# A change to a kernel

A Trainium2 kernel in raw Bass. Each change is traced through the code before it is run; then its result is given, and at the end why.

## The inputs

From the reference program:

~~~python
kernel_name = 'mk_perceiver_d1_seqx_r2_73cd9f'
~~~

The reference program's inputs, by name, type and shape:

~~~text
x: float32 [64, 32, 512]
ctx_1024: float32 [64, 257, 512]
mask_BxS2_if0: int32 [64, 257]
L0_xattn_Wk: float32 [512, 512]
L0_xattn_bk: float32 [512]
L0_xattn_Wv: float32 [512, 512]
L0_xattn_bv: float32 [512]
L0_xattn_Wq: float32 [512, 512]
L0_xattn_bq: float32 [512]
L0_xattn_Woff: float32 [80, 512]
L0_xattn_boff: float32 [80]
L0_xattn_Wo: float32 [512, 512]
L0_xattn_bo: float32 [512]
L0_attn_Wq: float32 [512, 512]
L0_attn_Wk: float32 [512, 512]
L0_attn_Wv: float32 [512, 512]
L0_attn_Wlr: float32 [512, 32]
L0_attn_Wo: float32 [512, 512]
L0_attn_conv_q: float32 [512, 4]
L0_attn_conv_k: float32 [512, 4]
L0_attn_conv_v: float32 [512, 4]
L0_attn_W_in_init: float32 [1, 4, 16, 32]
L0_attn_W_out_init: float32 [1, 4, 16, 32]
L0_ffn_gate_w: float32 [8, 512]
L0_ffn_expert_w: float32 [8, 512, 512]
~~~

## The kernel

This version passes the check below. Parts that the changes do not touch are left out, as marked.

~~~python
from contextlib import ExitStack
import numpy as np
import concourse.bass as bass
from concourse import mybir
F32 = mybir.dt.float32
I32 = mybir.dt.int32
ALU = mybir.AluOpType
ACT = mybir.ActivationFunctionType
AX = mybir.AxisListType.X
P = 128
B, L, D = 64, 32, 512
M = 257
H, HD = 16, 32
NK = 5
KC = D // P
HQ = P // HD
BG = 8
NG = B // BG
GT = BG * L
TT = GT // P
C = 16
DI = 4
E = 8
TAIL, HEAD = 8, 36
W = TAIL + HEAD
PAIRS = BG // 2
TILES = B * L // P
SLOTS = (B * L + E * (P - 1)) // P
# ... lines 29 to 32 left out
CI, CNEG, CBM, CHM, CCA, CMC = 0, P, 2 * P, 3 * P, 4 * P, 5 * P
# ... lines 34 to 38 left out
CIOTA = CTRI + P
CROW = CIOTA + P
# ... lines 41 to 63 left out
class Count:
    def __init__(self, sem, per=1, base=None):
        self.sem, self.per = sem, per
        self.base = (32 if per == 16 else per + 1) if base is None else base
    def at(self, i, j):
        return i * self.per + j + self.base
class Round:
    def __init__(self, i, p):
# ... lines 72 to 84 stand in the diff
    def link(self, instruction):
        self.n += 1
        instruction.then_inc(self.count.sem, 1)
        self.eng.wait_ge(self.count.sem, self.count.at(self.i, self.n))
        if self.settle:
            self.settle(self.eng)
    def close(self):
        assert self.n == self.count.per, (self.n, self.count.per)
def bc(ap, axis, n):
    shape = list(ap.shape)
    return ap.unsqueeze(axis).broadcast_to(shape[:axis] + [n] + shape[axis:])
# ... lines 96 to 98 left out
def layer_norm(nc, m, chain, x, h, stats, mv, rstd, var, std, tiles):
# ... lines 100 to 103 left out
        last = nc.vector.bn_aggr(mv[:, t, :], stats[:, t, :])
    last.then_inc(var.sem, 1)
    chain.eng.wait_ge(std.sem, std.at(chain.i, 1))
    chain.link(nc.vector.reciprocal(rstd[:, 0:tiles], rstd[:, 0:tiles]))
    last = None
    for t in range(tiles):
        last = nc.vector.tensor_scalar(h[:, t, :], x[:, t, :], mv[:, t, 0:1], rstd[:, t:t + 1],
                                       ALU.subtract, ALU.mult)
    return last
LN_LINKS = TT + 1
class Ring:
    def __init__(self, m, name, banks, plan):
        self.ps = m.ps(name, [P, banks, 512])
        self.names = [n for n, _ in plan]
        self.reader = dict(plan)
        self.banks = banks
        assert len(self.reader) == len(plan)
        self.filled = m.count(f"{name}_filled", len(plan))
        self.read = {e: m.count(f"{name}_read_{e}", sum(r == e for _, r in plan)) for e in sorted(set(self.reader.values()))}
        for c in self.read.values():
            assert c.base >= c.per
    def bank(self, name, parts=None):
        ps = self.ps[:, self.names.index(name) % self.banks, :]
        return ps if parts is None else ps.rearrange("p (g n) -> p g n", g=parts)
    def full(self, i, name):
        return self.filled.sem, self.filled.at(i, self.names.index(name) + 1)
# ... lines 130 to 135 stand in the diff
            return self.used(i, self.names[n - self.banks])
        last = max(x for x in range(len(self.names)) if x % self.banks == n)
        sem, value = self.used(i, self.names[last])
        return sem, value - self.read[self.reader[self.names[last]]].per
class Mem:
# ... lines 141 to 143 left out
    def sb(self, name, shape, dt=F32):
        return self.ctx.enter_context(self.nc.sbuf_tensor(f"{self.tag}_{name}", shape, dt))
    def ps(self, name, shape, dt=F32):
        return self.ctx.enter_context(self.nc.psum_tensor(f"{self.tag}_psum_{name}", shape, dt))
    def count(self, name, per=1, base=None):
        self.counts.append(Count(self.ctx.enter_context(self.nc.semaphore(f"{self.tag}_sem_{name}")), per, base))
        return self.counts[-1]
    def start(self, eng):
        for c in self.counts:
            if c.base:
                eng.sem_inc(c.sem, c.base)
    def settle(self, eng):
        if self.passed is None:
            self.passed = self.ctx.enter_context(self.nc.semaphore(f"{self.tag}_sem_passed"))
        eng.sem_inc(self.passed, 1)
def project_phase(nc, a, k):
    with ExitStack() as ctx:
# ... lines 161 to 164 left out
        QT = [m.sb(f"QT{p}", [P, KC, GT]) for p in range(2)]
# ... lines 166 to 182 left out
        link, olink = m.count("link", LN_LINKS), m.count("olink")
# ... lines 184 to 188 left out
        def _(sp):
            def load(t):
                sp.wait_ge(h_done.sem, h_done.at(t.r - 1, 0))
                sp.dma_start(xs[t.p][:], a["x_tok"][bass.ds(t.r, 1)].rearrange("o t p d -> (o p) t d")).then_inc(x_in[t.p].sem, 16)
# ... lines 193 to 205 left out
        def _(pool):
            m.start(pool)
        @block.vector
        def _(dve):
            def norm(t):
# ... lines 211 to 213 left out
                layer_norm(nc, m, chain, xs[t.p], h, stats, mv, rstd, var, std, TT).then_inc(h_done.sem, 1)
# ... lines 215 to 225 left out
            def group(t, last):
                if not last:
                    norm(t.next())
                offsets(t, Chain(dve, olink, t.r))
# ... lines 230 to 241 left out
            for j, full in enumerate((n_, rn)):
                pairs = bc(length_all[:, j, :], 2, NK).rearrange("p (u v) k -> p u v k", v=2)
# ... lines 244 to 247 left out
            ix, t0, t1 = k["ix"].rearrange("p u g v k -> p u g (v k)"), wide[0][:], wide[1][:]
# ... lines 249 to 251 left out
            ix, t0, t1, n_, rn = (v.rearrange(flat) for v in (ix, t0, t1, n_, rn))
# ... lines 253 to 273 left out
        def _(pe):
            def transposes(t):
                pe.wait_ge(h_done.sem, h_done.at(t.r, 1))
                pe.wait_ge(hT_done.sem, hT_done.at(t.r, 0))
                for j in range(TT):
                    for c in range(KC):
                        last = nc.tensor.transpose(ps_t[:, j, c * P:(c + 1) * P], h[:, j, c * P:(c + 1) * P], k["ident"])
                last.then_inc(tr_done.sem, 1)
            def group(t, last):
# ... lines 283 to 286 left out
                for e in range(KC):
                    for c in range(KC):
                        mm = nc.tensor.matmul(ps_q[:, e, :], Wq[:, c, e * P:(e + 1) * P], hT[t.p][:, c, :],
# ... lines 290 to 293 left out
                for j in range(TT):
                    for c in range(KC):
                        mm = nc.tensor.matmul(ps_o[:, j, :], QT[t.p][:, c, j * P:(j + 1) * P], Woff[:, c, :],
# ... lines 297 to 308 left out
        def _(act):
            def turned(t):
                act_deviation(nc, act, t.r, mv, rstd[:], var, std)
                act.wait_ge(tr_done.sem, tr_done.at(t.r, 1))
                act.wait_ge(q_done.sem, q_done.at(t.r - 1, 0))
                for j in range(TT):
                    nc.scalar.activation(hT[t.p][:, :, j * P:(j + 1) * P], ps_t[:, j, :].rearrange("p (c n) -> p c n", c=KC),
                                         ACT.Copy).then_inc(hT_done.sem, 1)
            def group(t, last):
# ... lines 318 to 341 left out
        self.top, self.tot = m.sb("top", [P, nu]), m.sb("tot", [P, nu])
# ... lines 343 to 371 left out
def attend_window_phase(nc, a, k):
    U = 2 * KC
    with ExitStack() as ctx:
# ... lines 375 to 379 left out
        KT, V = [m.sb(f"K{p}", [P, KC, BG, W]) for p in two], [m.sb(f"V{p}", [P, PAIRS, D]) for p in two]
# ... lines 381 to 383 left out
        ps_kv, ps_s = m.ps("kv", [P, 2, 512]), m.ps("s", [P, 2, 512])
        ps_at, ps_av = m.ps("at", [P, KC, P]), m.ps("av", [P, 2, KC, P])
# ... lines 386 to 397 left out
        av_ps.base = 2 * PAIRS + 1
        link, xlink = m.count("link", 3), m.count("xlink", 2)
# ... lines 400 to 403 left out
            def load(t, last):
                sp.wait_ge(cw_done.sem, cw_done.at(t.r, 0))
                sp.dma_start(craw[:], a["ctx"][bass.ds(t.r, 1), :, :, 0:W * BG].rearrange("o p c w -> (o p) c w")).then_inc(c_in.sem, 16)
                sp.wait_ge(s_ps.sem, s_ps.at(t.r - 1, 0))
                for hq in range(HQ):
                    rows = slice(hq * HD, (hq + 1) * HD)
                    sp.dma_start(Qblk[t.p][rows, :, :, hq * L:(hq + 1) * L],
                                 a["q_scr"][bass.ds(t.r, 1), rows].rearrange("o p k (b q) -> (o p) k b q", q=L)
                                 ).then_inc(q_in[t.p].sem, 16)
# ... lines 413 to 545 left out
        def _(act):
# ... lines 547 to 560 left out
            def group(t, last):
                n = t.next()
                for j in range(PAIRS):
# ... lines 564 to 576 left out
                    for hq in range(HQ):
                        rows = slice(hq * HD, (hq + 1) * HD)
                        mm = nc.scalar.activation(
# ... lines 580 to 598 left out
def attend_all_phase(nc, a, k):
    MT = [(0, P), (P, P), (2 * P, M - 2 * P)]
    with ExitStack() as ctx:
# ... lines 602 to 604 left out
        KT, V = m.sb("K", [P, KC, M]), m.sb("V", [P, len(MT), D])
# ... lines 606 to 615 left out
        link, plink = m.count("link", KC * ip.DVE_LINKS), m.count("plink", HQ)
        block = ctx.enter_context(nc.Block())
        @block.sync
        def _(sp):
            with sp.Fori(0, NG) as i:
# ... lines 621 to 624 left out
                sp.dma_start(a["c_scr"][bass.ds(i, 1)].rearrange("o p k t -> (o p) k t"), cT[:]).then_inc(c_out.sem, 16)
            sp.wait_ge(c_out.sem, c_out.at(NG, 0))
        @block.gpsimd
        def _(pool):
# ... lines 629 to 631 left out
            with pool.Fori(0, NG) as i:
                pool.wait_ge(q_in.sem, q_in.at(i, 16))
                m.settle(pool)
                with pool.Fori(0, PAIRS) as u:
                    for v in range(2):
# ... lines 637 to 640 left out
                        for hq in range(HQ):
                            rows = slice(hq * HD, hq * HD + HD)
                            steps.link(nc.gpsimd.tensor_copy(Qblk[rows, :, hq * L:(hq + 1) * L],
                                                             Q[rows, :, bass.ds(u * 2 * L + v * L, L)]))
                        pool.sem_inc(qb_done.sem, 1)
# ... lines 646 to 651 left out
        def _(dve):
# ... lines 653 to 668 left out
        def _(pe):
# ... lines 670 to 701 left out
        def _(act):
            with act.Fori(0, NG) as i:
                act.wait_ge(c_in.sem, c_in.at(i, 16))
                act.wait_ge(c_out.sem, c_out.at(i, 0))
                with act.Fori(0, BG) as b:
# ... lines 707 to 715 left out
                    for g in range(KC):
# ... lines 717 to 726 left out
                        act.wait_ge(av_ps.sem, av_ps.at(r, g + 1))
                        for hq in range(HQ):
                            rows = slice(hq * HD, (hq + 1) * HD)
                            last = nc.scalar.activation(cT[rows, g, :].rearrange("p (q b) -> p q b", b=BG)[:, :, bass.ds(b, 1)],
                                                        ps_av[rows, hq * L:(hq + 1) * L].unsqueeze(2),
# ... lines 732 to 747 stand in the diff
        cT, xs = m.sb("cT", [P, KC, GT]), m.sb("x", [P, TT, D])
        x1 = [m.sb(f"x1{p}", [P, TT, D]) for p in range(2)]
        h, x2 = m.sb("h", [P, TT, D]), m.sb("x2", [P, TT, D])
        stats, mv, rstd = m.sb("st", [P, TT, 6]), m.sb("mv", [P, TT, 2]), m.sb("rs", [P, TT])
        hT, hx = m.sb("hT", [P, KC, GT]), m.sb("hx", [P, KC, P])
        f = [{n: m.sb(f"{n}T{p}", [P, KC, GT]) for n in "qkv"} for p in range(2)]
# ... lines 754 to 763 stand in the diff
        win, wout, wrow = m.sb("win", [P, KC, P]), m.sb("wout", [P, KC, P]), m.sb("wrow", [P, KC, P])
        grad = m.sb("grad", [P, 2, 512])
        at, atT = m.sb("at", [P, 2, KC, P]), m.sb("atT", [P, 2, KC, P])
        atop, asum = m.sb("atop", [P, S2]), m.sb("asum", [P, S2])
        w = k["weights"]
        Wo, Wp, Wo2, Wlr = w["xWo"], {n: w[f"aW{n}"] for n in "qkv"}, w["aWo"], w["aWlr"]
# ... lines 770 to 773 left out
        head, causal = const[:, CHM:CHM + P], const[:, CCA:CCA + P]
        c_in, x_in, x_out = m.count("c_in", 16), m.count("x_in", 16), m.count("x_out", 16)
        setup = m.count("setup")
        x1_done, h_done, var, std = m.count("x1"), m.count("h"), m.count("var"), m.count("std")
        hT_done, hx_done = m.count("hT"), m.count("hx")
        base_done, conv_done = m.count("base", 3 * KC), m.count("conv", 3 * KC)
        z_done, za, ze, zp, zl, lr_done = (m.count(n) for n in ("z", "za", "ze", "zp", "zl", "lrd"))
        flink, clink, rlink = m.count("flink", LN_LINKS + 1), m.count("clink", 3 * KC * 2), m.count("rlink")
# ... lines 782 to 788 stand in the diff
        def _(sp):
            def load(t):
# ... lines 791 to 808 stand in the diff
                for c in range(KC):
# ... lines 810 to 815 stand in the diff
            for buf in (win0, wout0, wrow0):
                last = nc.vector.memset(buf[:], 0.0)
            st.link(last)
            for hq in range(HQ):
                rows, cols = slice(hq * HD, (hq + 1) * HD), slice(hq * HD, (hq + 1) * HD)
                for dst, src in ((win0, wi), (wout0, wt)):
                    nc.vector.tensor_copy(dst[rows, :, cols].rearrange("p g (b d) -> p g b d", b=BG), bc(src[rows], 2, BG))
                last = nc.vector.tensor_copy(wrow0[rows, :, cols], wr[rows])
            st.link(last)
            st.link(nc.vector.tensor_scalar_add(wsum[:], conv[:, :, :, 3], 1.0))
            nc.vector.memset(top[:], 0.0).then_inc(setup.sem, 1)
# ... lines 827 to 832 stand in the diff
                dve.wait_ge(*front.used(i, "y1"))
                ch.link(nc.vector.tensor_tensor(x[:], x[:], bc(bo[:], 1, TT), ALU.add))
                dve.sem_inc(x1_done.sem, 1)
                layer_norm(nc, m, ch, x, h, stats, mv, rstd, var, std, TT).then_inc(h_done.sem, 1)
                ch.close()
            def convolve(t, fills):
                for fill in fills:
# ... lines 840 to 844 left out
                    for s_ in (1, 2, 3):
                        tap = nc.vector.scalar_tensor_tensor(
                            y[:, s_ * BG:], front.bank(fill)[:, 0:GT - s_ * BG], conv[:, n, b, 3 - s_:4 - s_],
                            y[:, s_ * BG:], ALU.mult, ALU.add)
                        if s_ < 3:
                            ch.link(tap)
                    tap.then_inc(front.read["dve"].sem, 1)
# ... lines 852 to 885 stand in the diff
                by = tot[:].rearrange("p j (h b) -> p (j h) b", b=BG)
                ch.link(nc.vector.tensor_tensor(by, by, bc(own, 1, 2 * H), ALU.mult))
                rate = lrs[t.p][:, c, :].rearrange("p (h j) -> p h j", j=2)[:, :, 1]
                k_by = tot[:, 0, :].rearrange("p (h b) -> p h b", b=BG)
                ch.link(nc.vector.tensor_tensor(k_by, k_by, bc(rate, 2, BG), ALU.mult))
                nc.vector.tensor_tensor(rows, rows, bc(flat, 2, DI), ALU.mult).then_inc(p_done.sem, 1)
            def causal_products(i, c):
                for h_ in range(HQ):
                    n = f"qk{c}{h_}"
                    dve.wait_ge(*back.full(i, n))
                    nc.vector.tensor_tensor(qk[:, h_], back.bank(n, KC), bc(causal, 1, KC),
                                            ALU.mult).then_inc(back.read["dve"].sem, 1)
                dve.wait_ge(*back.used(i, f"qk{c}{HQ - 1}"))
                dve.sem_inc(qk_done.sem, 1)
            def add_own_heads(i, ch, fill, j, old, new):
                dve.wait_ge(*back.full(i, fill))
                g4 = grad[:, j, :].rearrange("p (g n) -> p g n", g=KC)
                nc.vector.tensor_tensor(g4, back.bank(fill, KC), bc(head, 1, KC), ALU.mult).then_inc(back.read["dve"].sem, 1)
                dve.wait_ge(*back.used(i, fill))
                return nc.vector.tensor_tensor(new[:], old[:], g4, ALU.add)
            def masked(i, fill, j):
                dve.wait_ge(*back.full(i, fill))
                nc.vector.tensor_tensor(at[:, j], back.bank(fill, KC), bc(neg, 1, KC), ALU.add).then_inc(back.read["dve"].sem, 1)
            def maxima(i, ch, it):
                dve.wait_ge(*back.used(i, f"so{it}"))
                ch.link(nc.vector.tensor_reduce(atop[:], at[:].rearrange("p j g n -> p (j g) n"), AX, ALU.max))
                nc.vector.tensor_scalar(atop[:], atop[:], -ATT_SCALE, None, ALU.mult).then_inc(s_done.sem, 1)
            def normalise(t, ch, it):
                dve.wait_ge(a_done.sem, a_done.at(t.r, it + 1))
                ch.link(nc.vector.reciprocal(asum[:], asum[:]))
                for j in range(2):
                    part = asum[:, j * KC:(j + 1) * KC]
                    mm = nc.vector.tensor_tensor(part, part, lrf[t.p][:, :, 1 - j], ALU.mult)
                ch.link(mm)
                by = at[:].rearrange("p j g n -> p (j g) n")
                nc.vector.tensor_tensor(by, by, bc(asum[:], 2, P), ALU.mult).then_inc(n_done.sem, 1)
# ... lines 922 to 971 stand in the diff
            def blocks(i, ring, fill, parts, pairs):
                pe.wait_ge(*ring.free(i, fill))
                out = ring.bank(fill, parts)
                for g, (lhsT, rhs) in enumerate(pairs):
                    last = nc.tensor.matmul(out[:, g, :], lhsT, rhs, start=True, stop=True)
                last.then_inc(ring.filled.sem, 1)
            def transposes(i, ring, fill, parts):
                pe.wait_ge(*ring.free(i, fill))
                out = ring.bank(fill, len(parts))
                for g, x in enumerate(parts):
                    last = nc.tensor.transpose(out[:, g, :], x, k["ident"])
                last.then_inc(ring.filled.sem, 1)
            def deep(i, ring, fill, n, lhsT, rhs):
                pe.wait_ge(*ring.free(i, fill))
                for c in range(KC):
                    last = nc.tensor.matmul(ring.bank(fill)[:, 0:n], lhsT(c), rhs(c), start=(c == 0), stop=(c == KC - 1))
                last.then_inc(ring.filled.sem, 1)
            def ahead(t, *fills):
                i = t.r
                for fill in fills:
# ... lines 992 to 1004 left out
                    else:
                        pe.wait_ge(*front.free(i, "lr"))
                        pe.wait_ge(hx_done.sem, hx_done.at(i, 1))
                        for part in range(3):
                            for c in range(KC):
                                tokens = hx[:, c, :] if part == 2 else hT[:, c, part * P:(part + 1) * P]
# ... lines 1011 to 1031 stand in the diff
                go = (lambda *fills: None) if last else (lambda *fills: ahead(n, *fills))
                pe.wait_ge(conv_done.sem, conv_done.at(i, 3 * KC))
                blocks(i, back, "sk0", KC, [(key[:, g, halves[0]], win0[:, g, :]) for g in by_g])
                blocks(i, back, "sq0", KC, [(q[:, g, halves[0]], win0[:, g, :]) for g in by_g])
# ... lines 1036 to 1060 stand in the diff
                        go("k0", "k1")
                        pe.wait_ge(w_done.sem, w_done.at(i, 2))
# ... lines 1063 to 1086 stand in the diff
            def take(i, fill, dst, parts=KC):
                act.wait_ge(*back.full(i, fill))
                nc.scalar.activation(dst, back.bank(fill, parts), ACT.Copy).then_inc(back.read["act"].sem, 1)
            def deviation(t):
                act_deviation(nc, act, t.r, mv, rstd[:], var, std)
            def turned(t):
                for j in range(TT):
                    act.wait_ge(*front.full(t.r, f"t{j}"))
                    nc.scalar.activation(hT[:, :, j * P:(j + 1) * P], front.bank(f"t{j}", KC), ACT.Copy).then_inc(front.read["act"].sem, 1)
                act.wait_ge(*front.used(t.r, "t1"))
                act.sem_inc(hT_done.sem, 1)
            def base(t, *fills):
                for fill in fills:
# ... lines 1100 to 1160 stand in the diff
    while step < n:
        nc.vector.tensor_copy(dst[:, 0:step], src[:, 0:step])
        chain.link(nc.vector.tensor_tensor(dst[:, step:n], src[:, step:n], src[:, 0:n - step], ALU.add))
        src, dst, step = dst, src, 2 * step
    return src
# ... lines 1166 to 1169 left out
def experts_phase(nc, a, k):
    with ExitStack() as ctx:
        m = Mem(nc, ctx, "ex")
        const = k["const"]
        order, before = const[:, CORD:CORD + E], const[:, CTRI:CTRI + P]
        number, rows = const[:, CIOTA:CIOTA + P], const[:, CROW:CROW + TILES]
# ... lines 1176 to 1210 left out
        def _(sp):
            def load(t):
                sp.wait_ge(h_done.sem, h_done.at(t.r - 1, 0))
                sp.dma_start(xs[t.p][:], a["x2_scr"][bass.ds(t.r, 1)].rearrange("o p t d -> (o p) t d")).then_inc(x_in[t.p].sem, 16)
# ... lines 1215 to 1220 left out
        def _(pool):
# ... lines 1222 to 1225 left out
            def index(t, buf, n):
                nc.gpsimd.tensor_copy(buf[:], row[:, bass.ds(t.r, 1)]).then_inc(index_done[n].sem, 1)
# ... lines 1228 to 1253 left out
        def _(dve):
            def norm(t):
                dve.wait_ge(x_in[t.p].sem, x_in[t.p].at(t.i, 16))
                dve.wait_ge(*turn.full(t.r - 2, "t1"))
                layer_norm(nc, m, Chain(dve, nlink, t.r), xs[t.p], h[t.p], stats, mv, rstd, var, std, TT).then_inc(h_done.sem, 1)
            def group(t, last):
                if not last:
                    norm(t.next())
                dve.wait_ge(*gate.full(t.r, "g"))
                nc.vector.tensor_copy(scores[:, bass.ds(t.r * TT, TT), :], gate.bank("g")[:, 0:TT * E].rearrange("p (t e) -> p t e", t=TT)
                                      ).then_inc(gate.read["dve"].sem, 1)
# ... lines 1265 to 1281 left out
            end = running_sum(nc, step, ends, E)
# ... lines 1283 to 1330 left out
        def _(pe):
            def turned(t):
                pe.wait_ge(h_done.sem, h_done.at(t.r, 1))
                for j in range(TT):
                    pe.wait_ge(*turn.free(t.r, f"t{j}"))
                    for c in range(KC):
                        last = nc.tensor.transpose(turn.bank(f"t{j}", KC)[:, c, :], h[t.p][:, j, c * P:(c + 1) * P], k["ident"])
                    last.then_inc(turn.filled.sem, 1)
            def group(t, last):
                pe.wait_ge(*turn.used(t.r, "t1"))
                pe.wait_ge(*gate.free(t.r, "g"))
                for j in range(TT):
                    for c in range(KC):
                        mm = nc.tensor.matmul(gate.bank("g")[:, j * E:(j + 1) * E], hT[:, j, c, :], Wg[:, c, :], start=(c == 0), stop=(c == KC - 1))
                mm.then_inc(gate.filled.sem, 1)
                if not last:
                    turned(t.next())
# ... lines 1348 to 1380 left out
            def turned(t):
                act_deviation(nc, act, t.r, mv, rstd[:], var, std)
                act.wait_ge(*gate.full(t.r - 1, "g"))
                for j in range(TT):
                    act.wait_ge(*turn.full(t.r, f"t{j}"))
                    nc.scalar.activation(hT[:, j], turn.bank(f"t{j}", KC), ACT.Copy).then_inc(turn.read["act"].sem, 1)
# ... lines 1387 to 1452 left out
~~~

## The check

Each version is built for the chip and then run in the instruction-level simulator with its race detector on. The run must end, and the outputs must be finite and agree with the reference within bounds. A version can fail by a data race, a semaphore race, a deadlock, NaN or inf, wrong values, a read of memory that it has not written, or a refusal by the build. The simulator fills memory that was never written with NaN and refuses most reads of bytes that still belong to an earlier tile.

## Change 1, to the kernel above

~~~diff
--- before.py
+++ after.py
@@ -72,13 +72,16 @@
         self.i, self.p, self.r = i, p, 2 * i + p
     def next(self):
         return Round(self.i + self.p, 1 - self.p)
+    def prev(self):
+        return Round(self.i + self.p - 1, 1 - self.p)
 def rounds(eng, n, emit, start=0):
-    pairs = (n - 1) // 2
-    with eng.Fori(start // 2, pairs) as i:
-        emit(Round(i, 0), False)
-        emit(Round(i, 1), False)
-    for p in range(n - 2 * pairs):
-        emit(Round(pairs, p), 2 * pairs + p == n - 1)
+    first, p = start // 2, start % 2
+    pairs = (n - start - 1) // 2
+    with eng.Fori(first, first + pairs) as i:
+        emit(Round(i, p), False)
+        emit(Round(i, p).next(), False)
+    for r in range(start + 2 * pairs, n):
+        emit(Round(r // 2, r % 2), r == n - 1)
 class Chain:
     def __init__(self, eng, count, i, settle=None):
         self.eng, self.count, self.i, self.n, self.settle = eng, count, i, 0, settle
@@ -130,6 +133,12 @@
     def used(self, i, name):
         n, e = self.names.index(name), self.reader[name]
         return self.read[e].sem, self.read[e].at(i, sum(self.reader[x] == e for x in self.names[:n + 1]))
+    def skip(self, pe, i, *names):
+        for name in names:
+            pe.wait_ge(*self.free(i, name))
+            pe.sem_inc(self.filled.sem, 1)
+    def skip_reads(self, eng, engine, *names):
+        eng.sem_inc(self.read[engine].sem, sum(self.reader[n] == engine for n in names))
     def free(self, i, name):
         n = self.names.index(name)
         if n >= self.banks:
@@ -732,16 +741,20 @@
                                                         ACT.Copy)
                         last.then_inc(av_cp.sem, 1)
 FRONT = ([("y0", "dve"), ("y1", "dve"), ("t0", "act"), ("t1", "act")]
-         + [(f"{n}{e}", "dve") for n in "qkv" for e in range(KC)] + [("lr", "dve")])
+         + [(f"q{e}", "dve") for e in range(KC)] + [("lr", "dve")] + [(f"{n}{e}", "dve") for n in "kv" for e in range(KC)])
 LINKS = 2 * (2 + 4) + 2 * 4
-BACK = ([("sk0", "dve"), ("sq0", "dve"), ("vt0", "act"), ("kt0", "act"), ("si0", "dve"), ("khT0", "act"), ("qhT0", "act"),
-         ("up", "dve")] + [(f"qk0{h}", "dve") for h in range(HQ)]
+BEGIN = [("sk0", "dve"), ("sq0", "dve"), ("vt0", "act"), ("kt0", "act"), ("si0", "dve")]
+END = [("khT1", "act"), ("qhT1", "act")] + [(f"qk1{h}", "dve") for h in range(HQ)] + [("o1", "act")]
+TURN = [("khT0", "act"), ("qhT0", "act")]
+LEAVE = [("z0", "dve"), ("z1", "dve")]
+BACK = (BEGIN + END + TURN + LEAVE + [("up", "dve")] + [(f"qk0{h}", "dve") for h in range(HQ)]
         + [("so0", "dve"), ("ti0", "act"), ("to0", "act"), ("o0", "act"), ("gi0", "dve"), ("go0", "dve"),
            ("si1", "dve"), ("so1", "dve"), ("ti1", "act"), ("to1", "act"), ("gi1", "dve"), ("go1", "dve"),
-           ("sk1", "dve"), ("sq1", "dve"), ("vt1", "act"), ("wo", "act"), ("khT1", "act"), ("qhT1", "act")]
-        + [(f"qk1{h}", "dve") for h in range(HQ)] + [("o1", "act"), ("z0", "dve"), ("z1", "dve")])
+           ("sk1", "dve"), ("sq1", "dve"), ("vt1", "act"), ("wo", "act")])
+BEGIN, END, TURN, LEAVE = ([n for n, _ in part] for part in (BEGIN, END, TURN, LEAVE))
 def fast_phase(nc, a, k):
     S2 = 2 * KC
+    FIRST, LAST, AFTER = (Round(r // 2, r % 2) for r in (0, NG - 1, NG))
     with ExitStack() as ctx:
         m = Mem(nc, ctx, "fw")
         front, back = Ring(m, "front", 4, FRONT), Ring(m, "back", 4, BACK)
@@ -754,10 +767,10 @@
         lr = m.sb("lr", [P, 3, 2 * H])
         lrs = [m.sb(f"lrs{p}", [P, 3, 2 * H]) for p in range(2)]
         lrf = [m.sb(f"lrf{p}", [P, KC, 2]) for p in range(2)]
-        vt, kt = m.sb("vt", [P, KC, P]), m.sb("kt", [P, KC, P])
-        e, top, tot = m.sb("e", [P, 2, 512]), m.sb("top", [P, 2, P]), m.sb("tot", [P, 2, P])
-        kh, qh = e[:, 0, :], e[:, 1, :]
-        khT, qhT = m.sb("khT", [P, KC, P]), m.sb("qhT", [P, KC, P])
+        chunks = range(L // C)
+        vt, kt = [m.sb(f"vt{c}", [P, KC, P]) for c in chunks], m.sb("kt", [P, KC, P])
+        e, top, tot = [m.sb(f"e{c}", [P, 2, 512]) for c in chunks], m.sb("top", [P, 2, P]), m.sb("tot", [P, 2, P])
+        khT, qhT = ([m.sb(f"{n}{c}", [P, KC, P]) for c in chunks] for n in ("khT", "qhT"))
         qk = m.sb("qk", [P, HQ, KC, P])
         oT = m.sb("oT", [P, KC, GT])
         win0, wout0, wrow0 = m.sb("win0", [P, KC, P]), m.sb("wout0", [P, KC, P]), m.sb("wrow0", [P, KC, P])
@@ -782,7 +795,7 @@
         d_done, e_done, p_done = m.count("d", 2), m.count("e", 2), m.count("p", 2)
         qk_done = m.count("qkd", 2)
         s_done, a_done, n_done, w_done = m.count("s", 2), m.count("a", 2), m.count("n", 2), m.count("w", 3)
-        x2_done = m.count("x2")
+        x2_done, kept = m.count("x2"), m.count("kept")
         link, slink = m.count("link", LINKS), m.count("slink", 3)
         block = ctx.enter_context(nc.Block())
         @block.sync
@@ -791,18 +804,22 @@
                 sp.wait_ge(x1_done.sem, x1_done.at(t.r, 0))
                 sp.dma_start(cT[:], a["c_scr"][bass.ds(t.r, 1)].rearrange("o p k t -> (o p) k t")).then_inc(c_in.sem, 16)
                 sp.dma_start(xs[:], a["x_lb"][bass.ds(t.r, 1)].rearrange("o p t d -> (o p) t d")).then_inc(x_in.sem, 16)
+            def store(t):
+                sp.wait_ge(x2_done.sem, x2_done.at(t.r, 1))
+                sp.dma_start(a["x2_scr"][bass.ds(t.r, 1)].rearrange("o p t d -> (o p) t d"), x2[:]).then_inc(x_out.sem, 16)
             def group(t, last):
                 if not last:
                     load(t.next())
-                sp.wait_ge(x2_done.sem, x2_done.at(t.r, 1))
-                sp.dma_start(a["x2_scr"][bass.ds(t.r, 1)].rearrange("o p t d -> (o p) t d"), x2[:]).then_inc(x_out.sem, 16)
-            load(Round(0, 0))
-            rounds(sp, NG, group)
+                store(t.prev())
+            load(FIRST)
+            load(FIRST.next())
+            rounds(sp, NG, group, 1)
+            store(LAST)
             sp.wait_ge(x_out.sem, x_out.at(NG, 0))
         @block.gpsimd
         def _(pool):
             m.start(pool)
-            with pool.Fori(0, NG) as i:
+            def first_tokens(i):
                 pool.wait_ge(hT_done.sem, hT_done.at(i, 1))
                 pool.wait_ge(*front.full(i, "y0"))
                 m.settle(pool)
@@ -810,6 +827,19 @@
                     src = bc(bc(hT[:, c, 0:BG], 1, HQ), 3, DI)
                     last = nc.gpsimd.tensor_copy(hx[:, c, :].rearrange("p (h b d) -> p h b d", h=HQ, b=BG), src)
                 last.then_inc(hx_done.sem, 1)
+            def keep(t):
+                pool.wait_ge(x1_done.sem, x1_done.at(t.r, 1))
+                pool.wait_ge(x_out.sem, x_out.at(t.r, 0))
+                m.settle(pool)
+                nc.gpsimd.tensor_copy(x2[:], x1[t.p][:]).then_inc(kept.sem, 1)
+            def group(t, last):
+                keep(t.prev())
+                if not last:
+                    first_tokens(t.next().r)
+            first_tokens(0)
+            first_tokens(1)
+            rounds(pool, NG, group, 1)
+            keep(LAST)
         @block.vector
         def _(dve):
             st = Chain(dve, slink, 0)
@@ -827,6 +857,7 @@
             def enter(t):
                 ch, x, i = Chain(dve, flink, t.r), x1[t.p], t.r
                 dve.wait_ge(x_in.sem, x_in.at(i, 16))
+                dve.wait_ge(kept.sem, kept.at(i - 2, 1))
                 for j in range(TT):
                     dve.wait_ge(*front.full(i, f"y{j}"))
                     nc.vector.tensor_tensor(x[:, j, :], front.bank(f"y{j}"), xs[:, j, :], ALU.add).then_inc(front.read["dve"].sem, 1)
@@ -852,34 +883,36 @@
                     if fill == "v3":
                         dve.wait_ge(*front.used(t.r, fill))
                         dve.sem_inc(conv_done.sem, 3 * KC)
-            def rates(t):
-                i, out = t.r, lrs[t.p]
-                dve.wait_ge(*front.full(i, "lr"))
+            def rates_in(t):
+                dve.wait_ge(*front.full(t.r, "lr"))
                 nc.vector.tensor_scalar(lr[:], front.bank("lr")[:, 0:6 * H].rearrange("p (c n) -> p c n", c=3), 0.001, None,
                                         ALU.add).then_inc(z_done.sem, 1)
-                dve.wait_ge(ze.sem, ze.at(i, 1))
-                nc.vector.tensor_scalar_add(out[:], out[:], 1.0).then_inc(zp.sem, 1)
-                dve.wait_ge(zl.sem, zl.at(i, 1))
-                Chain(dve, rlink, i).link(nc.vector.scalar_tensor_tensor(out[:], lr[:], 0.0, out[:], ALU.max, ALU.add))
+                dve.wait_ge(z_done.sem, z_done.at(t.r, 1))
+                dve.sem_inc(front.read["dve"].sem, 1)
+            def rates_add(t):
+                dve.wait_ge(ze.sem, ze.at(t.r, 1))
+                nc.vector.tensor_scalar_add(lrs[t.p][:], lrs[t.p][:], 1.0).then_inc(zp.sem, 1)
+            def rates_out(t):
+                out = lrs[t.p]
+                dve.wait_ge(zl.sem, zl.at(t.r, 1))
+                Chain(dve, rlink, t.r).link(nc.vector.scalar_tensor_tensor(out[:], lr[:], 0.0, out[:], ALU.max, ALU.add))
                 for hq in range(HQ):
                     rows = slice(hq * HD, (hq + 1) * HD)
                     src = out[rows, 2, :].rearrange("p (g h j) -> p g h j", g=KC, h=HQ)[:, :, hq, :]
                     copy = nc.vector.tensor_copy(lrf[t.p][rows], src)
                 copy.then_inc(lr_done.sem, 1)
-                dve.wait_ge(lr_done.sem, lr_done.at(i, 1))
-                dve.sem_inc(front.read["dve"].sem, 1)
             def exponents(i, ch, c):
                 for j, n in enumerate((f"sk{c}", f"sq{c}")):
                     dve.wait_ge(*back.full(i, n))
                     s = back.bank(n).rearrange("p (n d) -> p n d", d=DI)
                     ch.link(nc.vector.tensor_reduce(top[:, j, :], s, AX, ALU.max))
-                    nc.vector.tensor_tensor(e[:, j, :].rearrange("p (n d) -> p n d", d=DI), s, bc(top[:, j, :], 2, DI),
+                    nc.vector.tensor_tensor(e[c][:, j, :].rearrange("p (n d) -> p n d", d=DI), s, bc(top[:, j, :], 2, DI),
                                             ALU.subtract).then_inc(back.read["dve"].sem, 1)
                 dve.wait_ge(*back.used(i, f"sq{c}"))
                 dve.sem_inc(d_done.sem, 1)
             def weights(t, ch, c):
                 dve.wait_ge(e_done.sem, e_done.at(t.r, c + 1))
-                rows = e[:].rearrange("p j (n d) -> p (j n) d", d=DI)
+                rows = e[c][:].rearrange("p j (n d) -> p (j n) d", d=DI)
                 flat = tot[:].rearrange("p j n -> p (j n)")
                 ch.link(nc.vector.tensor_reduce(flat, rows, AX, ALU.add))
                 ch.link(nc.vector.reciprocal(flat, flat))
@@ -922,50 +955,65 @@
             def step_weights(i, ch, it):
                 ch.link(add_own_heads(i, ch, f"gi{it}", 0, wout, wout))
                 add_own_heads(i, ch, f"go{it}", 1, win0 if it == 0 else win, win).then_inc(w_done.sem, 1)
-            def leave(t):
-                dve.wait_ge(x_out.sem, x_out.at(t.r, 0))
+            def leave(t, i):
+                dve.wait_ge(kept.sem, kept.at(t.r, 1))
                 for j in range(TT):
-                    dve.wait_ge(*back.full(t.r, f"z{j}"))
-                    nc.vector.tensor_tensor(x2[:, j, :], back.bank(f"z{j}"), x1[t.p][:, j, :], ALU.add).then_inc(back.read["dve"].sem, 1)
-                dve.wait_ge(*back.used(t.r, "z1"))
+                    dve.wait_ge(*back.full(i, f"z{j}"))
+                    nc.vector.tensor_tensor(x2[:, j, :], back.bank(f"z{j}"), x2[:, j, :], ALU.add).then_inc(back.read["dve"].sem, 1)
+                dve.wait_ge(*back.used(i, "z1"))
                 dve.sem_inc(x2_done.sem, 1)
-            def group(t, last):
+            def group(t, last, has_prev=True):
                 n, i = t.next(), t.r
                 ch = Chain(dve, link, i)
                 ahead = (lambda *fills: None) if last else (lambda *fills: convolve(n, fills))
                 exponents(i, ch, 0)
                 masked(i, "si0", 0)
+                dve.wait_ge(lr_done.sem, lr_done.at(i, 1))
                 weights(t, ch, 0)
+                if has_prev:
+                    causal_products(i, 1)
+                else:
+                    back.skip_reads(dve, "dve", *END, *LEAVE)
                 if not last:
                     enter(n)
+                if has_prev:
+                    leave(t.prev(), i)
                 add_own_heads(i, ch, "up", 0, wout0, wout).then_inc(w_done.sem, 1)
                 causal_products(i, 0)
                 masked(i, "so0", 1)
                 maxima(i, ch, 0)
                 normalise(t, ch, 0)
                 ahead("q0", "q1", "q2", "q3")
+                if not last:
+                    rates_in(n)
                 step_weights(i, ch, 0)
                 masked(i, "si1", 0)
                 masked(i, "so1", 1)
                 maxima(i, ch, 1)
                 ahead("k0", "k1")
+                if not last:
+                    rates_add(n)
                 normalise(t, ch, 1)
                 ahead("k2", "k3", "v0", "v1")
                 step_weights(i, ch, 1)
+                ahead("v2")
+                if not last:
+                    rates_out(n)
                 exponents(i, ch, 1)
-                ahead("v2")
+                ahead("v3")
                 weights(t, ch, 1)
-                ahead("v3")
-                causal_products(i, 1)
-                if not last:
-                    rates(n)
-                leave(t)
                 ch.close()
-            first = Round(0, 0)
-            enter(first)
-            convolve(first, [x for x, _ in FRONT if x[0] in "qkv"])
-            rates(first)
-            rounds(dve, NG, group)
+            enter(FIRST)
+            convolve(FIRST, ["q0", "q1", "q2", "q3"])
+            rates_in(FIRST)
+            rates_add(FIRST)
+            convolve(FIRST, [f"{n}{e_}" for n in "kv" for e_ in range(KC)])
+            rates_out(FIRST)
+            group(FIRST, False, False)
+            rounds(dve, NG, group, 1)
+            back.skip_reads(dve, "dve", *BEGIN)
+            causal_products(NG, 1)
+            leave(LAST, NG)
         @block.tensor
         def _(pe):
             pe.wait_ge(setup.sem, setup.at(0, 1))
@@ -1011,21 +1059,30 @@
                                 mm = nc.tensor.matmul(front.bank("lr")[:, part * 2 * H:(part + 1) * 2 * H], tokens, Wlr[:, c, :],
                                                       start=(c == 0), stop=(c == KC - 1))
                         mm.then_inc(front.filled.sem, 1)
+            def turned_softmax(t, i, c):
+                pe.wait_ge(p_done.sem, p_done.at(t.r, c + 1))
+                transposes(i, back, f"khT{c}", [e[c][:, 0, g * P:(g + 1) * P] for g in range(KC)])
+                transposes(i, back, f"qhT{c}", [e[c][:, 1, g * P:(g + 1) * P] for g in range(KC)])
             def causal(i, c):
+                pe.wait_ge(*back.used(i, f"qhT{c}"))
                 for h_ in range(HQ):
                     r = slice(h_ * HD, (h_ + 1) * HD)
-                    blocks(i, back, f"qk{c}{h_}", KC, [(khT[r, g, :], qhT[r, g, :]) for g in range(KC)])
-            def output(i, c):
+                    blocks(i, back, f"qk{c}{h_}", KC, [(khT[c][r, g, :], qhT[c][r, g, :]) for g in range(KC)])
+            def output(t, i, c):
                 pe.wait_ge(*back.free(i, f"o{c}"))
-                pe.wait_ge(qk_done.sem, qk_done.at(i, c + 1))
+                pe.wait_ge(qk_done.sem, qk_done.at(t.r, c + 1))
                 out, w_row = back.bank(f"o{c}", KC), wrow if c else wrow0
                 for g in range(KC):
-                    nc.tensor.matmul(out[:, g, :], w_row[:, g, :], qhT[:, g, :], start=True, stop=False)
+                    nc.tensor.matmul(out[:, g, :], w_row[:, g, :], qhT[c][:, g, :], start=True, stop=False)
                     for h_ in range(HQ):
                         r = slice(h_ * HD, (h_ + 1) * HD)
-                        mm = nc.tensor.matmul(out[r, g, :], vt[:, g, r], qk[:, h_, g, :], start=False, stop=True)
+                        mm = nc.tensor.matmul(out[r, g, :], vt[c][:, g, r], qk[:, h_, g, :], start=False, stop=True)
                 mm.then_inc(back.filled.sem, 1)
-            def group(t, last):
+            def project(i):
+                pe.wait_ge(*back.used(i, "o1"))
+                for j in range(TT):
+                    deep(i, back, f"z{j}", D, lambda c: oT[:, c, j * P:(j + 1) * P], lambda c: Wo2[:, c, :])
+            def group(t, last, has_prev=True):
                 n, i = t.next(), t.r
                 q, key, v = (f[t.p][x] for x in "qkv")
                 by_g, halves = range(KC), [slice(0, P), slice(P, 2 * P)]
@@ -1036,25 +1093,34 @@
                 transposes(i, back, "vt0", [v[:, g, halves[0]] for g in by_g])
                 transposes(i, back, "kt0", [key[:, g, halves[0]] for g in by_g])
                 blocks(i, back, "si0", KC, [(win0[:, g, :], key[:, g, halves[0]]) for g in by_g])
-                go("y0", "y1")
-                pe.wait_ge(p_done.sem, p_done.at(i, 1))
-                transposes(i, back, "khT0", [kh[:, g * P:(g + 1) * P] for g in by_g])
-                transposes(i, back, "qhT0", [qh[:, g * P:(g + 1) * P] for g in by_g])
-                pe.wait_ge(*back.used(i, "kt0"))
-                blocks(i, back, "up", KC, [(vt[:, g, :], kh[:, g * P:(g + 1) * P]) for g in by_g])
-                pe.wait_ge(*back.used(i, "qhT0"))
+                if has_prev:
+                    turned_softmax(t.prev(), i, 1)
+                    go("y0", "y1")
+                    causal(i, 1)
+                    output(t.prev(), i, 1)
+                else:
+                    go("y0", "y1")
+                    back.skip(pe, i, *END)
+                turned_softmax(t, i, 0)
+                if has_prev:
+                    project(i)
+                else:
+                    back.skip(pe, i, *LEAVE)
+                pe.wait_ge(*back.used(i, "vt0"))
+                blocks(i, back, "up", KC, [(vt[0][:, g, :], e[0][:, 0, g * P:(g + 1) * P]) for g in by_g])
+                go("t0", "t1")
                 causal(i, 0)
                 pe.wait_ge(w_done.sem, w_done.at(i, 1))
                 blocks(i, back, "so0", KC, [(wout[:, g, :], v[:, g, halves[0]]) for g in by_g])
-                go("t0", "t1", "q0", "q1", "q2", "q3")
+                go("q0", "q1", "q2", "q3", "lr")
                 for it in range(2):
                     pe.wait_ge(n_done.sem, n_done.at(i, it + 1))
                     transposes(i, back, f"ti{it}", [at[:, 0, g, :] for g in by_g])
                     transposes(i, back, f"to{it}", [at[:, 1, g, :] for g in by_g])
                     if it == 0:
-                        output(i, 0)
+                        output(t, i, 0)
                     pe.wait_ge(*back.used(i, f"ti{it}"))
-                    blocks(i, back, f"gi{it}", KC, [(vt[:, g, :], atT[:, 0, g, :]) for g in by_g])
+                    blocks(i, back, f"gi{it}", KC, [(vt[0][:, g, :], atT[:, 0, g, :]) for g in by_g])
                     pe.wait_ge(*back.used(i, f"to{it}"))
                     blocks(i, back, f"go{it}", KC, [(kt[:, g, :], atT[:, 1, g, :]) for g in by_g])
                     if it == 0:
@@ -1063,24 +1129,21 @@
                         blocks(i, back, "si1", KC, [(win[:, g, :], key[:, g, halves[0]]) for g in by_g])
                         blocks(i, back, "so1", KC, [(wout[:, g, :], v[:, g, halves[0]]) for g in by_g])
                         go("k2", "k3", "v0", "v1")
-                go("v2")
+                go("v2", "v3")
                 pe.wait_ge(w_done.sem, w_done.at(i, 3))
                 blocks(i, back, "sk1", KC, [(key[:, g, halves[1]], win[:, g, :]) for g in by_g])
                 blocks(i, back, "sq1", KC, [(q[:, g, halves[1]], win[:, g, :]) for g in by_g])
                 transposes(i, back, "vt1", [v[:, g, halves[1]] for g in by_g])
                 transposes(i, back, "wo", [wout[:, g, :] for g in by_g])
-                go("v3", "lr")
-                pe.wait_ge(p_done.sem, p_done.at(i, 2))
-                transposes(i, back, "khT1", [kh[:, g * P:(g + 1) * P] for g in by_g])
-                transposes(i, back, "qhT1", [qh[:, g * P:(g + 1) * P] for g in by_g])
-                pe.wait_ge(*back.used(i, "qhT1"))
-                causal(i, 1)
-                output(i, 1)
-                pe.wait_ge(*back.used(i, "o1"))
-                for j in range(TT):
-                    deep(i, back, f"z{j}", D, lambda c: oT[:, c, j * P:(j + 1) * P], lambda c: Wo2[:, c, :])
-            ahead(Round(0, 0), *[x for x, _ in FRONT])
-            rounds(pe, NG, group)
+            ahead(FIRST, *[x for x, _ in FRONT])
+            group(FIRST, False, False)
+            rounds(pe, NG, group, 1)
+            back.skip(pe, NG, *BEGIN)
+            turned_softmax(LAST, NG, 1)
+            causal(NG, 1)
+            output(LAST, NG, 1)
+            back.skip(pe, NG, *TURN)
+            project(NG)
         @block.scalar
         def _(act):
             act.wait_ge(setup.sem, setup.at(0, 1))
@@ -1100,61 +1163,71 @@
                     act.wait_ge(*front.full(t.r, fill))
                     nc.scalar.activation(f[t.p][fill[0]][:, int(fill[1]), :], front.bank(fill)[:, 0:GT], ACT.Copy,
                                          scale=wsum[:, "qkv".index(fill[0]), int(fill[1]):int(fill[1]) + 1]).then_inc(base_done.sem, 1)
-            def rates(t):
-                i, out = t.r, lrs[t.p]
-                act.wait_ge(z_done.sem, z_done.at(i, 1))
+            def rates_exp(t):
+                out = lrs[t.p]
+                act.wait_ge(z_done.sem, z_done.at(t.r, 1))
                 nc.scalar.activation(out[:], lr[:], ACT.Abs).then_inc(za.sem, 1)
-                act.wait_ge(za.sem, za.at(i, 1))
+                act.wait_ge(za.sem, za.at(t.r, 1))
                 nc.scalar.activation(out[:], out[:], ACT.Exp, scale=-1.0).then_inc(ze.sem, 1)
-                act.wait_ge(zp.sem, zp.at(i, 1))
-                nc.scalar.activation(out[:], out[:], ACT.Ln).then_inc(zl.sem, 1)
+            def rates_ln(t):
+                act.wait_ge(zp.sem, zp.at(t.r, 1))
+                nc.scalar.activation(lrs[t.p][:], lrs[t.p][:], ACT.Ln).then_inc(zl.sem, 1)
             def exponentials(i, c):
                 act.wait_ge(d_done.sem, d_done.at(i, c + 1))
-                nc.scalar.activation(e[:], e[:], ACT.Exp).then_inc(e_done.sem, 1)
+                nc.scalar.activation(e[c][:], e[c][:], ACT.Exp).then_inc(e_done.sem, 1)
             def row_exponentials(i, it):
                 act.wait_ge(s_done.sem, s_done.at(i, it + 1))
                 for n in range(S2):
                     mm = nc.scalar.activation(at[:, n // KC, n % KC, :], at[:, n // KC, n % KC, :], ACT.Exp,
                                               bias=atop[:, n:n + 1], scale=ATT_SCALE, accum_out=asum[:, n:n + 1])
                 mm.then_inc(a_done.sem, 1)
-            def group(t, last):
+            def end(i):
+                take(i, "khT1", khT[1][:])
+                take(i, "qhT1", qhT[1][:])
+                take(i, "o1", oT[:, :, P:2 * P])
+            def group(t, last, has_prev=True):
                 n, i = t.next(), t.r
                 ahead = (lambda *fills: None) if last else (lambda *fills: base(n, *fills))
-                take(i, "vt0", vt[:])
+                take(i, "vt0", vt[0][:])
                 take(i, "kt0", kt[:])
                 exponentials(i, 0)
+                if has_prev:
+                    end(i)
+                else:
+                    back.skip_reads(act, "act", *END, *LEAVE)
+                take(i, "khT0", khT[0][:])
+                take(i, "qhT0", qhT[0][:])
                 if not last:
                     deviation(n)
-                take(i, "khT0", khT[:])
-                take(i, "qhT0", qhT[:])
+                    turned(n)
                 row_exponentials(i, 0)
-                if not last:
-                    turned(n)
                 ahead("q0", "q1", "q2", "q3")
                 take(i, "ti0", atT[:, 0])
                 take(i, "to0", atT[:, 1])
                 take(i, "o0", oT[:, :, 0:P])
+                if not last:
+                    rates_exp(n)
                 ahead("k0", "k1")
                 row_exponentials(i, 1)
                 ahead("k2", "k3", "v0", "v1")
                 take(i, "ti1", atT[:, 0])
                 take(i, "to1", atT[:, 1])
-                ahead("v2")
-                take(i, "vt1", vt[:])
+                if not last:
+                    rates_ln(n)
+                ahead("v2", "v3")
+                take(i, "vt1", vt[1][:])
                 exponentials(i, 1)
                 take(i, "wo", wrow[:])
-                ahead("v3")
-                take(i, "khT1", khT[:])
-                take(i, "qhT1", qhT[:])
-                if not last:
-                    rates(n)
-                take(i, "o1", oT[:, :, P:2 * P])
-            first = Round(0, 0)
-            deviation(first)
-            turned(first)
-            base(first, *[x for x, _ in FRONT if x[0] in "qkv"])
-            rates(first)
-            rounds(act, NG, group)
+            deviation(FIRST)
+            turned(FIRST)
+            base(FIRST, "q0", "q1", "q2", "q3")
+            rates_exp(FIRST)
+            base(FIRST, *[f"{n}{e_}" for n in "kv" for e_ in range(KC)])
+            rates_ln(FIRST)
+            group(FIRST, False, False)
+            rounds(act, NG, group, 1)
+            back.skip_reads(act, "act", *BEGIN)
+            end(NG)
 def running_sum(nc, chain, bufs, n):
     src, dst = bufs
     step = 1
~~~

### Trace

1. The diff, in its order.
 - `Round.prev` is added, and `rounds` accepts an odd `start`.
 - `Ring.skip` and `Ring.skip_reads` are added. They raise `filled` and `read[...]` with bare `sem_inc`.
 - FRONT moves `lr` to index 8. BACK becomes BEGIN, END, TURN, LEAVE, then the rest.
 - `vt`, `e`, `khT` and `qhT` are split per chunk. `kept` is new.
 - SP stores one round late.
 - Pool gains `keep`, copying `x1[p]` to `x2`.
 - DVE splits `rates`, delays chunk 1's causal products and `leave`, and adds a prologue group and an epilogue.
 - PE delays `khT1`..`o1` and `z0`, `z1`, and skips fills at both ends.
 - ACT delays `end`, splits `rates`, and calls `skip_reads` at both ends.

2. Loop bounds. With NG=8 and start=1, `first=0`, `p=1`, `pairs=3`. `Fori(0,3)` emits r = 1,2; 3,4; 5,6, and the tail emits r=7 with last true. FIRST is r=0, so every round occurs once. `prev` of r=2 is Round(1+0-1, 1), which is r=1. This closes.

3. BACK banks. Indices are sk0..si0 0-4, khT1 5, qhT1 6, qk10..qk13 7-10, o1 11, khT0 12, qhT0 13, z0 14, z1 15, up 16, qk00..qk03 17-20, so0 21, ti0 22, to0 23, o0 24, gi0 25, go0 26, si1 27, so1 28, ti1 29, to1 30, gi1 31, go1 32, sk1 33, sq1 34, vt1 35, wo 36. PE's steady issue follows that order. DVE reads sk0, sq0, si0, qk1*, z0, z1, up, qk0*, so0, gi0, go0 and so on, 23 in all. ACT reads 14: vt0, kt0, khT1, qhT1, o1, khT0, qhT0, ti0, to0, o0, ti1, to1, vt1, wo. Both match the ring.

4. FRONT. It has 17 fills: y0, y1, t0, t1, q0..q3, lr, k0..k3, v0..v3. `lr` at 8 waits for q0's read, and DVE runs `rates_in` after q3. k0 at 9 waits for q1. The `go` calls keep that order. `rates_add` waits for `ze`, given by `rates_exp` after q3's base. `rates_out` waits for `zl`, and ACT runs `rates_ln` before its v2. No cycle is seen.

5. Does the delayed work deadlock? In round 1 PE needs `p_done.at(0,2)`, raised by DVE at the end of round 0. ACT takes khT1 and qhT1 after `exponentials(i, 0)`. DVE's `enter(n)` needs `std`, which ACT supplies after khT0 and qhT0. Those need `p_done.at(i,1)`, raised before `enter`. This closes. `enter(2)` waits for `kept.at(0,1)`. Pool's `keep(0)` has only two waits of its own, for `x1_done` for r=0 and for `x_out.at(0,0)`, which equals the base 32. `leave(0)`, `store(0)` and `keep(1)` then follow one another.

6. Buffers. `qk` for chunk 1 is rewritten after `full(i,"qk10")`, and PE's earlier `output(prev, 0)` precedes that fill. The chunk 0 rewrite waits for qk00, after `output(prev, 1)`. `wrow` is rewritten by `wo` later in the round, after `output(prev, 1)`. `oT[..0:P]` is replaced after o0, later than `project(i)` on PE. x2 is copied only after the preceding store through `x_out`, and `leave` waits for `kept`. These close. Pool's copy is SBUF to SBUF, legal for that engine.

7. `skip` on PE. The lines are `pe.wait_ge(*self.free(i, name))` and `pe.sem_inc(self.filled.sem, 1)`. A real fill uses `last.then_inc(ring.filled.sem, 1)`. Is the bare increment ordered behind earlier fills still in flight? The Trainium skill's page on PSUM says a sequencer instruction waits only for earlier ones to be dispatched, so its increment may fire before the matmul finishes. FIFO order of matmuls does not cover it. Elsewhere the kernel precedes such increments with a completion wait, as in `act.wait_ge(*front.used(t.r, "t1"))` before `act.sem_inc(hT_done.sem, 1)`.

8. Prologue values, r=0, filled base F=38. `group(FIRST, False, False)` issues si0, whose completion gives F+5. The front fills y0, y1 raise another semaphore. Skip khT1 waits for `used(0,"sq0")`, skip qhT1 for vt0, skip qk10 for kt0, and skip qk11 for si0. The sq0 wait proves that sq0 is filled and read. It does not prove that vt0, kt0 or si0 have completed. The first bare increment can therefore precede theirs, and ACT's or DVE's wait for one of those values can be met by it. The later skips do carry waits for vt0, kt0 and si0, but those waits are themselves met through the early count.

9. A clearer site, the same round. `turned_softmax(t, i, 0)` issues khT0 (F+13) and qhT0 (F+14). Next comes `back.skip(pe, i, *LEAVE)`. z0 waits for qk13's read and z1 for o1's. Both reads were given by `skip_reads(... *END, *LEAVE)` and do not depend on khT0 or qhT0. With both transpose batches in flight, two bare increments can bring the count to F+14. ACT's `take(i, "khT0", ...)` wait for F+13 is met by z0's skip, and it may read the bank PE is writing. No line between orders them.

10. The epilogue repeats it. `output(LAST, NG, 1)` raises `filled` on its last matmul. `back.skip(pe, NG, *TURN)` waits for qk11 and qk12 only, whose reads preceded output through `qk_done`. The two increments can run ahead of o1's, and ACT's wait for `full(NG, "o1")` can be met by khT0's skip.

11. `skip_reads` on DVE. At r=0 it follows `weights`, whose four `ch.link` waits come after the read of si0, so earlier read increments have landed. In the epilogue it follows the last `weights` in the same way. Those sites close.

12. `skip_reads` on ACT. At r=0 the order is take vt0, take kt0, `exponentials(i, 0)`, then a bare +3. The `d_done` wait comes from DVE's sk0 and sq0 work and says nothing of kt0's activation; nothing awaits `e_done` on ACT. PE's wait for `used(0,"kt0")`, base+2, can be met by the +3. In the epilogue, `take(i, "wo", wrow[:])` is followed directly by +2, while PE's first skip waits for wo's read. That is a second unordered increment on a shared counter.

13. Weighing. The schedule shows no cycle, and buffer reuse closes under correct counts. Pool's `keep` is the riskiest new data access and closes through `x_out` and `kept`. The bare increments do not close. In round 0 `filled` and `read[act]` receive sequencer increments unordered with completion increments of the same counter, while other engines wait for exact values. The resulting early PSUM read is secondary, since it passes through the misattributed count. The expected first failure is a semaphore race in the prologue, at the END and LEAVE skips; the remaining doubt is how the detector treats a bare increment behind engine work.

Verdict before the run: it fails with a semaphore race (chance of passing: 17 in 100).

### Result

The version failed with a semaphore race.

~~~text
SemaphoreRace: PE (I-5434) increments semaphore 178:fw_sem_back_filled from 43 to 44 and is not ordered after Activation (I-6996)'s wait for it >= 41, which can be met by PE (I-5411) (incremented it to 41) and also by this update: on hardware the wait may pass after either.
~~~

## Trying a fix

Step 8: in `skip`, khT1's bare increment to 44 waits for sq0's read, not for vt0's fill (41, awaited by Activation). A repair must order every earlier increment before it. Both helpers need that wait, which also mends steps 9, 10 and 12.

~~~diff
--- before.py
+++ after.py
@@ -137,6 +137,9 @@
         for name in names:
             pe.wait_ge(*self.free(i, name))
+            pe.wait_ge(self.filled.sem, self.filled.at(i, self.names.index(name)))
             pe.sem_inc(self.filled.sem, 1)
-    def skip_reads(self, eng, engine, *names):
+    def skip_reads(self, eng, engine, i, *names):
+        before = self.names[:self.names.index(names[0])]
+        eng.wait_ge(self.read[engine].sem, self.read[engine].at(i, sum(self.reader[n] == engine for n in before)))
         eng.sem_inc(self.read[engine].sem, sum(self.reader[n] == engine for n in names))
     def free(self, i, name):
@@ -974,5 +977,5 @@
                     causal_products(i, 1)
                 else:
-                    back.skip_reads(dve, "dve", *END, *LEAVE)
+                    back.skip_reads(dve, "dve", 0, *END, *LEAVE)
                 if not last:
                     enter(n)
@@ -1012,5 +1015,5 @@
             group(FIRST, False, False)
             rounds(dve, NG, group, 1)
-            back.skip_reads(dve, "dve", *BEGIN)
+            back.skip_reads(dve, "dve", NG, *BEGIN)
             causal_products(NG, 1)
             leave(LAST, NG)
@@ -1195,5 +1198,5 @@
                     end(i)
                 else:
-                    back.skip_reads(act, "act", *END, *LEAVE)
+                    back.skip_reads(act, "act", 0, *END, *LEAVE)
                 take(i, "khT0", khT[0][:])
                 take(i, "qhT0", qhT[0][:])
@@ -1227,5 +1230,5 @@
             group(FIRST, False, False)
             rounds(act, NG, group, 1)
-            back.skip_reads(act, "act", *BEGIN)
+            back.skip_reads(act, "act", NG, *BEGIN)
             end(NG)
 def running_sum(nc, chain, bufs, n):
~~~

Each bare increment now follows a wait for exactly the count of its predecessors: 43 before khT1's skip, and two ACT or three DVE reads before the prologue's `skip_reads`. In the epilogue the waits in `skip_reads` use `at(NG, 0)`. Beyond the base that Pool adds at the start, every awaited increment comes from earlier work of the same engine, so no cycle over engines arises. The remaining risk is a wrong index or a separate fault in the delayed schedule that the first message hid; the recount found neither. Chance of passing: 82 in 100.

The patched version passed the check.

The pass bears out the cause that the message names, and the check met no second fault; nothing was run on a chip. It is a cure: bare increments follow completions. "A repair must order every earlier increment before it" is too strict: a bare increment ordered after the waits that it could meet would be safe too. The new wait is also more than some places need: DVE's two `skip_reads` sites already closed (step 11), and within one run of skips only the first wait adds order. Given up is PE's freedom to pass a skip with fills in flight. The `skip_reads` half was not tested alone. The printed lines show no other place to mend.

## Why change 1 failed

The deciding rule: an update that could meet a wait for at least a count must be ordered after that wait, or after the increments that the wait counted. A wait for an older buffer's reader gives neither for later fills.

The Trainium skill's PSUM page gives the hardware ground: a sequencer instruction waits only for earlier ones to be dispatched, not completed. A chip could therefore read vt0's bank while PE writes it (not run). The old kernel had no skipped fills; its printed helpers raised `filled` by `then_inc` on the last matmul or transpose.

The trace in hindsight. Step 8 decided it. Step 13's doubt, how the detector treats a bare increment behind engine work, is settled: it is not taken as ordered. Steps 9, 10 and 12 name further sites: the LEAVE skip (51 and 52 to be met early), the TURN skip, and ACT's +3 and +2. No run reports them, but the code supports them, and the patched version has none of them, since both helpers now wait for the preceding count first. Step 11's reading, that DVE's sites close, stands by the code; no run tested it. Two steps leaned on left-out lines: step 5 takes it that `act_deviation`, whose body is not printed, raises `std`, and step 8 takes it that the fills of y0 and y1, also not printed, raise only the front ring's counter. The message contradicts neither.

To carry over. When a change replaces skipped work with a bare `sem_inc` on a counter that engine instructions also raise on completion, check that the bare increment is ordered after the earlier increments, for example by a wait on the same queue for the counter's preceding value, or after every wait that it could meet. A wait for an older buffer's reader does not prove that the latest fills have landed.
